# A change to a kernel

A Trainium2 kernel in Tile. Each change is traced through the code before it is run; then its result is given, and at the end why.

## The kernel

This version passes the check below. Parts that the changes do not touch are left out, as marked.

~~~python
from contextlib import ExitStack
import concourse.bass as bass
import concourse.tile as tile
from concourse import mybir
from concourse.masks import make_identity
from concourse._compat import with_exitstack
FP = mybir.dt.float32
AF = mybir.ActivationFunctionType
ALU = mybir.AluOpType
AX = mybir.AxisListType
PSUM = bass.MemoryType.PSUM
P = 128
NEG = -1.0e30
def steps(*gens):
    for g in gens:
        yield from g
@with_exitstack
def hybrid_block_kernel(ctx: ExitStack, tc: tile.TileContext, ins: dict, out: bass.AP):
    nc = tc.nc
    x = ins["x"]
    B, C, HW = x.shape
    W = 64
    NC = C // P
    TB = 512
    NT = TB // P
    NBI = HW // TB
    NB = B * NBI
    E = ins["w1b"].shape[0]
    WIN = 64
    GRP = C // 32
    SCALE = float(C) ** -0.5
    EPS = 1e-5
    XBUFS = 3
    TBUFS = 4
    XW = TB + 2 * W
    AHEAD = NBI
    FETCH = 2
    I32, U32 = mybir.dt.int32, mybir.dt.uint32
    ENG = mybir.EngineType
    GROUPS = (*[2] * 13, *[1] * 6)
    assert sum(GROUPS) == NB
    first_of = [sum(GROUPS[:k]) for k in range(len(GROUPS))]
    where = [(k, j) for k, n in enumerate(GROUPS) for j in range(n)]
    U = 2
    UP = U * P
    slots_of = [2 * n * TB // UP for n in GROUPS]
    slots_of[0] -= E - 1
    slots_of[-1] += 2 * (E - 1)
    assert slots_of[0] > 0
    first_slot = [sum(slots_of[:k]) for k in range(len(GROUPS) + 1)]
    SLOTS = max(slots_of)
    N = B * HW
    ROOM = N + UP
    RW = C + 2 * E
    IN_RANGE = "a slot's expert and row are computed on the chip from counts of a known sum"
    const = ctx.enter_context(tc.tile_pool(name="const", bufs=1))
    xsp = ctx.enter_context(tc.tile_pool(name="xsp", bufs=3))
    xp = ctx.enter_context(tc.tile_pool(name="xp", bufs=XBUFS))
    xtp = ctx.enter_context(tc.tile_pool(name="xtp", bufs=TBUFS))
    vp = ctx.enter_context(tc.tile_pool(name="vp", bufs=3))
    w1p = ctx.enter_context(tc.tile_pool(name="w1p", bufs=1))
    w2p = ctx.enter_context(tc.tile_pool(name="w2p", bufs=2))
    w3p = ctx.enter_context(tc.tile_pool(name="w3p", bufs=3))
    w4p = ctx.enter_context(tc.tile_pool(name="w4p", bufs=4))
    rowp = ctx.enter_context(tc.tile_pool(name="rowp", bufs=7))
    w1sp = ctx.enter_context(tc.tile_pool(name="w1sp", bufs=3))
    hbm = ctx.enter_context(tc.tile_pool(name="hbm", bufs=1, space=bass.MemoryType.DRAM))
    ps_a = ctx.enter_context(tc.tile_pool(name="ps_a", bufs=5, space=PSUM))
    ps_s = ctx.enter_context(tc.tile_pool(name="ps_s", bufs=3, space=PSUM))
    xt, xT = {}, {}
    def load_x(g):
        if g >= NB:
            return
        b, i = divmod(g, NBI)
        t = xp.tile([P, NC, XW], FP, tag="x", name=f"x_{g}")
        lo, hi = max(0, i * TB - W), min(HW, i * TB + TB + W)
        at = lo - (i * TB - W)
        nc.sync.dma_start(
            t[:, :, at : at + hi - lo], x[b, :, lo:hi].rearrange("(c p) n -> p c n", p=P)
        )
        xt[g] = t
    def load_xT(g):
        if g >= NB:
            return
        b, i = divmod(g, NBI)
        t = xtp.tile([P, NT, C], FP, tag="xT", name=f"xT_{g}")
        nc.sync.dma_start(
            t, ins["xT"][b, i * TB : (i + 1) * TB, :].rearrange("(t p) c -> p t c", p=P)
        )
        xT[g] = t
    xs_of, stats = {}, {}
    def load_xs(g):
        if g >= NB:
            return
        b, i = divmod(g, NBI)
        pool, tag = (xtp, "xT") if g < NBI and g % 3 else (xsp, "xs")
        t = pool.tile([P, NC, TB], FP, tag=tag, name=f"xs_{g}")
        nc.sync.dma_start(
            t, x[b, :, i * TB : (i + 1) * TB].rearrange("(c p) n -> p c n", p=P)
        )
        xs_of[g] = t
    def channel_stats(g):
        if g >= NB:
            return
        b, i = divmod(g, NBI)
        t = xs_of.pop(g)
        if i == 0:
            stats[b] = w2p.tile([P, NC, NBI, 6], FP, tag="stats", name=f"stats_{b}")
        for c in range(NC):
            inst = nc.vector.bn_stats(stats[b][:, c, i, :], t[:, c, :])
            if b:
                tc.keep_in_program_order(inst)
# ... lines 113 to 117 left out
    def load_const(name, shape, src):
        t = const.tile(shape, FP, tag=name, name=name)
        nc.scalar.dma_start(t, src)
        return t
    def proj_w(*names):
        t = w2p.tile([P, len(names), NC, C], FP, tag="xc", name=names[0])
        for n, name in enumerate(names):
            nc.scalar.dma_start(t[:, n], ins[name].rearrange("(c p) o -> p c o", p=P))
        return (t[:, n] for n in range(len(names)))
# ... lines 127 to 129 left out
    outb = const.tile([P, C], FP, tag="outb", name="outb")
    nc.scalar.dma_start(outb, ins["bo"].partition_broadcast(P))
    A = ins["WpT"].shape[1]
    wpr = const.tile([P, NC, A + E], FP, tag="wpr", name="wpr")
# ... lines 134 to 138 left out
    w1b = const.tile([P, E, F1 + NC], FP, tag="w1b", name="w1b")
    w2 = const.tile([P, E, NC, C], FP, tag="w2", name="w2")
    b2b = const.tile([P, E, C], FP, tag="b2b", name="b2b")
    def load_experts():
        nc.sync.dma_start(w1b, ins["w1b"].rearrange("e p n -> p e n"))
        for e in range(E):
            nc.sync.dma_start(w2[:, e], ins["w2"][e].rearrange("(c p) f -> p c f", p=P))
        nc.sync.dma_start(b2b, ins["b2"].partition_broadcast(P))
    ident = const.tile([P, P], FP, tag="ident", name="ident")
    make_identity(nc, ident)
    nhalf = const.tile([P, 4], FP, tag="nhalf", name="nhalf")
    nc.gpsimd.memset(nhalf, -0.5)
    gavg = const.tile([P, P], FP, tag="gavg", name="gavg")
# ... lines 152 to 155 left out
        base=0, pattern=[[-GRP, P // GRP], [0, GRP]], channel_multiplier=1,
# ... lines 157 to 159 left out
        base=GRP - 1, pattern=[[GRP, P // GRP], [0, GRP]], channel_multiplier=-1,
    )
    NK = 4 * W
    mask = const.tile([P, NK], FP, tag="mask", name="mask")
    nc.gpsimd.memset(mask, NEG)
    pads = const.tile([P, 3], FP, tag="pads", name="pads")
# ... lines 166 to 182 left out
    for n in range(4):
        t = const.tile([P, NK + 3], FP, tag=f"logits_{n}", name=f"logits_{n}")
        nc.gpsimd.tensor_copy(t[:, NK:], pads)
        logits.append(t)
    band = const.tile([P, P], FP, tag="band", name="band")
# ... lines 188 to 190 left out
        base=0, pattern=[[1, P]], channel_multiplier=-1,
    )
    nc.gpsimd.affine_select(
        out=band, in_=band, compare_op=ALU.is_ge, fill=0.0,
        base=WIN - 1, pattern=[[-1, P]], channel_multiplier=1,
    )
    bandl = const.tile([P, WIN], FP, tag="bandl", name="bandl")
    nc.gpsimd.memset(bandl, 1.0)
    nc.gpsimd.affine_select(
        out=bandl[0:WIN], in_=bandl[0:WIN], compare_op=ALU.is_ge, fill=0.0,
        base=0, pattern=[[1, WIN]], channel_multiplier=-1,
    )
    nc.gpsimd.affine_select(
        out=bandl[WIN:P], in_=bandl[WIN:P], compare_op=ALU.is_ge, fill=0.0,
        base=-1, pattern=[[-1, WIN]], channel_multiplier=1,
    )
    before_ = const.tile([P, P], FP, tag="before", name="before")
    nc.gpsimd.memset(before_, 1.0)
    nc.gpsimd.affine_select(
        out=before_, in_=before_, compare_op=ALU.is_gt, fill=0.0,
        base=0, pattern=[[1, P]], channel_multiplier=-1,
    )
    ones = const.tile([P, P], FP, tag="ones", name="ones")
    nc.gpsimd.memset(ones, 1.0)
    def iota(name, shape, pattern, base=0, by_partition=0):
        t = const.tile(shape, FP, tag=name, name=name)
        nc.gpsimd.iota(
            t, pattern=pattern, base=base, channel_multiplier=by_partition,
            allow_small_or_imprecise_dtypes=True,
        )
        return t
    favour = iota("favour", [P, NT, E], [[0, NT], [-1, E]], base=E)
    region = iota("region", [P, E], [[ROOM, E]])
    place = iota("place", [P, NT], [[P, NT]], by_partition=1)
    upto = const.tile([1, E, E], FP, tag="upto", name="upto")
    nc.gpsimd.memset(upto, 1.0)
    nc.gpsimd.affine_select(
        out=upto, in_=upto, compare_op=ALU.is_ge, fill=0.0,
        base=0, pattern=[[1, E], [-1, E]], channel_multiplier=0,
    )
    slot_no = iota("slot_no", [1, SLOTS], [[1, SLOTS]])
    slot_row = iota("slot_row", [1, SLOTS], [[UP, SLOTS]])
    given = const.tile([1, E], FP, tag="given", name="given")
    nc.gpsimd.memset(given, 0.0)
    base = const.tile([1, E + 1], FP, tag="base", name="base")
    nc.gpsimd.memset(base, float(E * ROOM))
    blank = const.tile([P, U, RW], FP, tag="blank", name="blank")
    nc.gpsimd.memset(blank, 0.0)
    nc.vector.tensor_scalar_add(
        blank[:, :, C + E :].bitcast(U32), place[:, 0:U].unsqueeze(2).to_broadcast([P, U, E]),
        float(N),
    )
    rows_in = hbm.tile([E * ROOM + UP, RW], FP, tag="rows_in", name="rows_in")
    def rows_at(at):
        return rows_in[bass.ds(at, UP), :].rearrange("(t p) r -> p t r", p=P)
    nc.sync.dma_start(rows_at(E * ROOM), blank)
    stored = [
        nc.sync.dma_start(
            out[N:, :].rearrange("(t p) c -> p t c", p=P), blank[:, :, 0:C]
        ).ins
    ]
    def rsqrt(out_, var, eps, n, name):
        ve = w4p.tile([P, 4], FP, tag="ve", name=f"ve_{name}")
        nc.vector.tensor_scalar_add(ve[:, :n], var, eps)
        nc.gpsimd.tensor_tensor(out_, ve[:, :n], nhalf[:, :n], ALU.pow)
    def rsqrt_v(out_, var, eps, n, name):
        def four(tag, dtype=FP):
            return w4p.tile([P, 4], dtype, tag=tag, name=f"{tag}_{name}")[:, :n]
        ve, guess, t = four("nve"), four("guess", I32), four("nt")
        nc.vector.tensor_scalar_add(ve, var, eps)
        nc.vector.tensor_single_scalar(guess, ve.bitcast(I32), 1, op=ALU.arith_shift_right)
        nc.vector.tensor_scalar(guess, guess, -1.0, float(0x5F3759DF), ALU.mult, ALU.add)
        y = guess.bitcast(FP)
        for last in (False, False, True):
            nc.vector.tensor_mul(t, y, y)
            nc.vector.scalar_tensor_tensor(t, t, -0.5, ve, ALU.mult, ALU.mult)
            new = out_ if last else y
            nc.vector.scalar_tensor_tensor(new, t, 1.5, y, ALU.add, ALU.mult)
    qk = const.tile([P, NC, C], FP, tag="qk", name="qk")
    qb = const.tile([P, NC], FP, tag="qb", name="qb")
    vo = const.tile([P, NC, C + 1], FP, tag="vo", name="vo")
    qbk = const.tile([P, 1], FP, tag="qbk", name="qbk")
    bqb = w3p.tile([P, 2, NC, P], FP, tag="xl_tok", name="bqb")
    for ci in range(NC):
        nc.gpsimd.tensor_copy(bqb[:, 0, ci, :], bq[:, ci : ci + 1].to_broadcast([P, P]))
        nc.gpsimd.tensor_copy(bqb[:, 1, ci, :], bv[:, ci : ci + 1].to_broadcast([P, P]))
    def product(dst, pairs, n, name):
        ps = ps_a.tile([P, n], FP, tag="a", name=f"pw_{name}")
        for k, (lhsT, rhs) in enumerate(pairs):
            nc.tensor.matmul(ps, lhsT, rhs, start=(k == 0), stop=(k == NC - 1))
        return ps
    for c in range(NC):
        cols = slice(c * P, (c + 1) * P)
        both = range(NC)
# ... lines 285 to 296 left out
    mean_c = const.tile([P, P], FP, tag="mean_c", name="mean_c")
# ... lines 298 to 302 left out
    def image_norm(b):
        mv = w2p.tile([P, NC, 2], FP, tag="imv", name=f"imv_{b}")
        for c in range(NC):
            nc.vector.bn_aggr(mv[:, c, :], stats[b][:, c].rearrange("p i s -> p (i s)"))
        mean = w2p.tile([P, NC], FP, tag="imean", name=f"imean_{b}")
        nc.vector.tensor_copy(mean, mv[:, :, 0])
        gm = ps_a.tile([P, NC], FP, tag="a", name=f"gm_{b}")
        nc.tensor.matmul(gm, gavg, mean, start=True, stop=True)
        spread = w2p.tile([P, NC], FP, tag="ispread", name=f"ispread_{b}")
# ... lines 312 to 314 left out
        gv = ps_a.tile([P, NC], FP, tag="a", name=f"gv_{b}")
        nc.tensor.matmul(gv, gavg, spread, start=True, stop=True)
        vc = w2p.tile([P, NC], FP, tag="ivc", name=f"ivc_{b}")
        nc.vector.scalar_tensor_tensor(vc, gv, EPS, mv[:, :, 1], ALU.mult, ALU.add)
        rc = w2p.tile([P, NC], FP, tag="irc", name=f"irc_{b}")
# ... lines 320 to 322 left out
    def produce(g):
# ... lines 324 to 342 left out
        v = vp.tile([P, NT, C + 1], FP, tag="v", name=f"v_{g}")
        vt[g] = v
        if i == 0:
            v0[b] = w1p.tile([P, C + 1], FP, tag="v0", name=f"v0_{b}")
        for j in range(0 if i == 0 else 1, NT + 1):
            ps = ps_a.tile([P, C + 1], FP, tag="a", name=f"psv_{g}_{j}")
# ... lines 349 to 357 left out
        first = v0[b] if i == 0 else vt[g - 1][:, NT - 1, :]
        qdotb = w2p.tile([P, NT], FP, tag="qdotb", name=f"qdotb_{g}")
        ct[g] = qdotb
        H = P // 2
# ... lines 362 to 368 left out
        q = w2p.tile([P, NC, TB], FP, tag="q", name=f"q_{g}")
        qt[g] = q
        for co in range(NC):
            ps = ps_a.tile([P, TB], FP, tag="a", name=f"psq_{g}_{co}")
            for ci in range(NC):
                nc.tensor.matmul(
                    ps, qk[:, ci, co * P : (co + 1) * P], t[:, ci, W : W + TB],
                    start=(ci == 0), stop=(ci == NC - 1),
                )
            nc.scalar.activation(q[:, co, :], ps, AF.Identity, bias=qb[:, co : co + 1])
            if co == NC - 1:
                tc.keep_in_program_order(nc.vector.tensor_add(
                    xT[g], xT[g], outb.unsqueeze(1).to_broadcast([P, NT, C])
                ))
            yield
    def token_norm(srcs, name, rsqrt=rsqrt):
        mv = w2p.tile([P, NT, 2], FP, tag="tmv", name=f"tmv_{name}")
        for t, src in enumerate(srcs):
            st = w4p.tile([P, 6], FP, tag="tst", name=f"tst_{name}_{t}")
            nc.vector.bn_stats(st, src)
            nc.vector.bn_aggr(mv[:, t, :], st)
        rstd = w2p.tile([P, NT], FP, tag="trstd", name=f"trstd_{name}")
        rsqrt(rstd, mv[:, :, 1], 1e-5, NT, name)
        return mv, rstd
    wxs, sums, table, norm1 = {}, {}, {}, {}
    hots, chosens, tokens = {}, {}, {}
    dispatched = {k: [] for k in range(len(GROUPS))}
    latest = []
    def paced(inst):
        if latest:
            tc.add_manual_dep(
                inst.ins, latest[-1].name,
                mybir.DependencyInfo(mybir.DependencyClass.Sync, mybir.DependencyReason.DATA),
                reason="pace of the indirect transfers",
            )
        return inst
    def attend(g):
        if g >= NB:
            return
        b, i = divmod(g, NBI)
        t_, v, q, x1T = xn.pop(g), vt[g], qt.pop(g), xT[g]
        first = v0[b] if i == 0 else vt[g - 1][:, NT - 1, :]
        def softmax(pair):
            top = w4p.tile([P, 2], FP, tag="stop", name=f"stop_{g}_{pair}")
            rows = []
            for u in range(2):
                t = pair + u
                ps = ps_a.tile([P, NK], FP, tag="a", name=f"pss_{g}_{t}")
                for ci in range(NC):
                    nc.tensor.matmul(
                        ps, q[:, ci, t * P : (t + 1) * P], t_[:, ci, t * P : t * P + NK],
                        start=(ci == 0), stop=(ci == NC - 1),
# ... lines 421 to 430 left out
            pe = w2p.tile([P, 2, NK + 3], FP, tag="pe", name=f"pe_{g}_{pair}")
            den = w4p.tile([P, 2], FP, tag="den", name=f"den_{g}_{pair}")
# ... lines 433 to 439 left out
        def apply(pair, pe, den):
            pt = ps_a.tile([P, 2, 2, P], FP, tag="a", name=f"ptp_{g}_{pair}")
# ... lines 442 to 444 left out
            pT = w2p.tile([P, 2, 2, P], FP, tag="pT", name=f"pT_{g}_{pair}")
            latest.append(nc.scalar.copy(pT, pt).ins)
            yield
            ps = ps_a.tile([P, 2, C], FP, tag="a", name=f"psc_{g}_{pair}")
# ... lines 449 to 468 left out
        norm1[g] = token_norm([x1T[:, t, :] for t in range(NT)], f"a{g}")
    def tail(g):
# ... lines 471 to 474 left out
        xc = w2p.tile([P, NC, TB], FP, tag="xc", name=f"xc_{g}")
        for c in range(NC):
            pt = ps_a.tile([P, TB], FP, tag="a", name=f"ptx_{g}_{c}")
            for t in range(NT):
                nc.tensor.transpose(
                    pt[:, t * P : (t + 1) * P], x1T[:, t, c * P : (c + 1) * P], ident
                )
            nc.scalar.copy(xc[:, c, :], pt)
        yield
        mv, rstd = norm1.pop(g)
        pj = w2p.tile([P, NT, A], FP, tag="pj", name=f"pj_{g}")
        y8 = w2p.tile([P, NT, E], FP, tag="y8", name=f"y8_{g}")
        for pair in range(0, NT, 2):
            ps = ps_a.tile([P, 2, A + E], FP, tag="a", name=f"psp_{g}_{pair}")
            for u in range(2):
                t = pair + u
                for ci in range(NC):
                    nc.tensor.matmul(
                        ps[:, u, :], xc[:, ci, t * P : (t + 1) * P], wpr[:, ci, :],
                        start=(ci == 0), stop=(ci == NC - 1),
                    )
            for u in range(2):
                t = pair + u
                nc.vector.scalar_tensor_tensor(
                    pj[:, t, :], ps[:, u, 0:A], rstd[:, t : t + 1], bp, ALU.mult, ALU.add
                )
            nc.vector.tensor_copy(y8[:, pair : pair + 2, :], ps[:, :, A:])
            yield
        nc.scalar.activation(pj, pj, AF.Tanh)
        nc.vector.tensor_mul(pj, pj, wg.unsqueeze(1).to_broadcast([P, NT, A]))
        z = w2p.tile([P, NT], FP, tag="z", name=f"z_{g}")
        nc.vector.tensor_reduce(z, pj, AX.X, ALU.add)
        yield
        wx = w2p.tile([P, NT, C + 1 + E], FP, tag="wx", name=f"wx_{g}")
        wxs[g] = wx
        nc.scalar.activation(z, z, AF.Exp, scale=-1.0)
        nc.vector.tensor_scalar_add(z, z, 1.0)
        nc.vector.reciprocal(wx[:, :, C], z)
        gr = w2p.tile([P, NT], FP, tag="gr", name=f"gr_{g}")
        nc.vector.tensor_mul(gr, wx[:, :, C], rstd)
        for t in range(NT):
            nc.vector.tensor_scalar(
                wx[:, t, 0:C], x1T[:, t, :], mv[:, t, 0:1], gr[:, t : t + 1],
                ALU.subtract, ALU.mult,
            )
        nc.vector.tensor_mul(
            wx[:, :, C + 1 :], y8, gr.unsqueeze(2).to_broadcast([P, NT, E])
        )
        yield
        wl = w1p.tile([P, NT, C + 1 + E], FP, tag="wl", name=f"wl_{g}")
        if i == 0:
            nc.vector.memset(wl[WIN:P, 0, :], 0.0)
        else:
            nc.scalar.copy(wl[WIN:P, 0, :], wxs[g - 1][WIN:P, NT - 1, :])
        nc.scalar.copy(wl[WIN:P, 1:NT, :], wx[WIN:P, 0 : NT - 1, :])
        nc.scalar.copy(wl[0:WIN], wx[0:WIN])
        yield
        t2 = x1T
        lg = w2p.tile([P, NT, E], FP, tag="lg", name=f"lg_{g}")
        for t in range(NT):
            ps = ps_a.tile([P, C + 1 + E], FP, tag="a", name=f"psw_{g}_{t}")
            nc.tensor.matmul(ps[0:WIN], bandl, wl[:, t, :], start=True, stop=True)
            nc.tensor.matmul(ps[WIN:P], band[:, WIN:P], wx[:, t, :], start=True, stop=True)
            rden = w4p.tile([P, 1], FP, tag="rden", name=f"rden_{g}_{t}")
            nc.vector.reciprocal(rden, ps[:, C : C + 1])
            nc.vector.scalar_tensor_tensor(
                t2[:, t, :], ps[:, 0:C], rden, x1T[:, t, :], ALU.mult, ALU.add
            )
            nc.vector.scalar_tensor_tensor(
                lg[:, t, :], ps[:, C + 1 :], rden, y8[:, t, :], ALU.mult, ALU.add
            )
            if t == 1:
                yield
        mv, rstd = token_norm([t2[:, t, :] for t in range(NT)], f"f{g}", rsqrt_v)
        tok = w3p.tile([P, NT, RW], FP, tag="xl_tok", name=f"tok_{g}")
        for t in range(NT):
            nc.vector.tensor_scalar(
                tok[:, t, 0:C], t2[:, t, :], mv[:, t, 0:1], rstd[:, t : t + 1],
                ALU.subtract, ALU.mult,
            )
        scale = w2p.tile([P, 2, NT], FP, tag="scale", name=f"scale_{g}")
        nc.vector.tensor_scalar_add(scale[:, 0, :], rstd, 1.0)
        nc.vector.scalar_tensor_tensor(
            scale[:, 1, :], mv[:, :, 0], -1.0, rstd, ALU.mult, ALU.mult
        )
        for t in range(NT):
# ... lines 561 to 566 left out
        ).ins
        tc.declare_no_dep(inst, group="adds", reason="sums of other blocks' rows")
        tc.add_to_no_dep_group("stores", inst)
        stored.append(inst)
        load_xT(g + TBUFS)
        yield
        all_e = [P, NT, E]
        hot = hots[g] = w2p.tile([P, 2, NT, E], FP, tag="hot", name=f"hot_{g}")
        comb = w2p.tile([P, 2, NT], FP, tag="comb", name=f"comb_{g}")
        best = w2p.tile([P, 2, NT], FP, tag="best", name=f"best_{g}")
        for c in range(2):
            nc.vector.tensor_reduce(best[:, c, :], lg, AX.X, ALU.max)
            at = w2p.tile(all_e, FP, tag="at", name=f"at_{g}_{c}")
            nc.vector.tensor_tensor(
                at, lg, best[:, c, :].unsqueeze(2).to_broadcast(all_e), ALU.is_ge
            )
            nc.vector.tensor_mul(at, at, favour)
            first = w2p.tile([P, NT], FP, tag="first", name=f"first_{g}_{c}")
            nc.vector.tensor_reduce(first, at, AX.X, ALU.max)
            nc.vector.tensor_tensor(
                hot[:, c], at, first.unsqueeze(2).to_broadcast(all_e), ALU.is_equal
            )
            if c == 0:
                nc.vector.scalar_tensor_tensor(lg, hot[:, 0], NEG, lg, ALU.mult, ALU.add)
        diff = w2p.tile([P, NT], FP, tag="diff", name=f"diff_{g}")
        nc.vector.tensor_sub(diff, best[:, 0, :], best[:, 1, :])
        nc.vector.tensor_mul(diff, diff, rstd)
        nc.scalar.activation(diff, diff, AF.Tanh, scale=0.5)
        nc.vector.tensor_scalar(comb[:, 0, :], diff, 0.5, 0.5, ALU.mult, ALU.add)
        nc.vector.tensor_scalar(comb[:, 1, :], diff, -0.5, 0.5, ALU.mult, ALU.add)
        chosen = w2p.tile([P, NT, E], FP, tag="chosen", name=f"chosen_{g}")
        nc.vector.tensor_add(chosen, hot[:, 0], hot[:, 1])
        weight = w2p.tile([P, 2, NT, E], FP, tag="weight", name=f"weight_{g}")
        nc.vector.tensor_mul(
            weight, hot, comb.unsqueeze(3).to_broadcast([P, 2, NT, E])
        )
        nc.vector.tensor_add(tok[:, :, C : C + E], weight[:, 0], weight[:, 1])
        nc.vector.tensor_scalar_add(
            tok[:, :, C + E :].bitcast(U32), place.unsqueeze(2).to_broadcast([P, NT, E]),
            float(g * TB),
        )
        chosens[g] = chosen
        tokens[g] = tok
        yield
    def ranks(g):
        if not 0 <= g < NB:
            return
        k, j = where[g]
        n_blocks = GROUPS[k]
        hot = hots.pop(g)
        chosen, tok = chosens.pop(g), tokens.pop(g)
        yield
        yield
        psk = ps_a.tile([P, 2, NT, E], FP, tag="a", name=f"psk2_{g}")
        flat = chosen.rearrange("p t e -> p (t e)")
        nc.tensor.matmul(
            psk[:, 0].rearrange("p t e -> p (t e)"), before_, flat, start=True, stop=True
        )
        nc.tensor.matmul(
            psk[:, 1].rearrange("p t e -> p (t e)"), ones, flat, start=True, stop=True
        )
        so_far = w2p.tile([P, NT + 1, E], FP, tag="so_far", name=f"so_far_{g}")
        nc.vector.tensor_copy(so_far[:, 0, :], region if g == 0 else sums[g - 1][:, NT, :])
        for t in range(NT):
            nc.vector.tensor_add(so_far[:, t + 1, :], so_far[:, t, :], psk[:, 1, t, :])
        sums[g] = so_far
        row = w2p.tile([P, NT, E], FP, tag="row", name=f"row_{g}")
        nc.vector.tensor_add(row, psk[:, 0], so_far[:, 0:NT, :])
        own = w2p.tile([P, 2, NT, E], FP, tag="own", name=f"own_{g}")
        nc.vector.tensor_mul(own, hot, row.unsqueeze(1).to_broadcast([P, 2, NT, E]))
        rowf = w2p.tile([P, 2, NT], FP, tag="rowf", name=f"rowf_{g}")
        nc.vector.tensor_reduce(rowf, own, AX.X, ALU.add)
        rows = w3p.tile([P, 2, NT], U32, tag="rows", name=f"rows_{g}")
        nc.vector.tensor_copy(rows, rowf)
        yield
        def dispatch(inst):
            for i in range(k + 1):
                tc.declare_no_dep(
                    inst, group=f"dispatch_{i}", reason="no two tokens have one row"
                )
            tc.declare_no_dep(inst, group="fetch", reason="fetched rows are not written again")
            tc.add_to_no_dep_group(f"dispatch_{k}", inst)
            dispatched[k].append(inst)
            return inst
        def give(t, c):
            return nc.gpsimd.indirect_dma_start(
                out=rows_in[:, :],
                out_offset=bass.IndirectOffsetOnAxis(ap=rows[:, c, t : t + 1], axis=0),
                in_=tok[:, t, :], in_offset=None,
            )
        for t in range(NT):
            for c in range(2):
                if not first_of[3] <= g < NB - 2:
                    give_rows(0, k)
                    dispatch(paced(give(t, c)).ins)
                else:
                    waiting.append((k, lambda t=t, c=c: in_turn(
                        dispatch(give(t, c).ins), adds[-1:], given_rows
                    )))
            yield
        if j < n_blocks - 1:
            return
        n_slots, final = slots_of[k], g == NB - 1
        if final:
            pad = w2p.tile([1, E], I32, tag="pad", name=f"pad_{k}")
            nc.vector.tensor_copy(pad, so_far[0:1, NT, :])
            for e in range(E):
                at = nc.values_load(
                    pad[0:1, e : e + 1], engines=[ENG.SP], min_val=0, max_val=E * ROOM - UP,
                    skip_runtime_bounds_check_because=IN_RANGE,
                )
                dispatch(nc.sync.dma_start(rows_at(at), blank).ins)
            yield
        def small(name, shape=(1, E), dtype=FP):
            return w1p.tile(list(shape), dtype, tag=name, name=f"{name}_{k}")
        full = small("full", dtype=I32)
        nc.vector.scalar_tensor_tensor(
            full, so_far[0:1, NT, :], float(UP - 1) if final else 0.0, region[0:1],
            ALU.add, ALU.subtract,
        )
        nc.vector.tensor_single_scalar(full, full, UP.bit_length() - 1, op=ALU.arith_shift_right)
        slots, ends, end, start = small("slots"), small("ends", (1, E, E)), small("end"), small("start")
        nc.vector.tensor_copy(slots, full)
        nc.vector.tensor_sub(slots, slots, given)
        nc.vector.tensor_mul(ends, upto, slots.unsqueeze(1).to_broadcast([1, E, E]))
        nc.vector.tensor_reduce(end, ends, AX.X, ALU.add)
        nc.vector.tensor_sub(start, end, slots)
        step = small("step")
        nc.vector.tensor_sub(base[:, 0:E], given, start)
        nc.vector.scalar_tensor_tensor(
            base[:, 0:E], base[:, 0:E], float(UP), region[0:1], ALU.mult, ALU.add
        )
        nc.vector.tensor_sub(step, base[:, 1:], base[:, 0:E])
        yield
        nc.vector.tensor_scalar(start, start, -1.0, float(n_slots), ALU.mult, ALU.add)
        nc.vector.scalar_tensor_tensor(start, start, 0.0, slots, ALU.max, ALU.min)
        nc.vector.tensor_add(given, given, start)
        by_e = [1, n_slots, E]
        past = w1p.tile([1, SLOTS, E], FP, tag="past", name=f"past_{k}")[:, 0:n_slots]
        nc.vector.tensor_tensor(
            past, slot_no[:, 0:n_slots].unsqueeze(2).to_broadcast(by_e),
            end.unsqueeze(1).to_broadcast(by_e), ALU.is_ge,
        )
        which = small("which", (1, SLOTS))[:, 0:n_slots]
        nc.vector.tensor_reduce(which, past, AX.X, ALU.add)
        tab = table[k] = w3p.tile([1, 2, SLOTS], I32, tag="tab", name=f"tab_{k}")
        nc.vector.tensor_scalar_min(tab[:, 0, 0:n_slots], which, float(E - 1))
        yield
        nc.vector.tensor_mul(past, past, step.unsqueeze(1).to_broadcast(by_e))
        first_row = small("first_row", (1, SLOTS))[:, 0:n_slots]
        nc.vector.tensor_reduce(first_row, past, AX.X, ALU.add)
        nc.vector.scalar_tensor_tensor(
            first_row, first_row, base[:, 0:1], slot_row[:, 0:n_slots], ALU.add, ALU.add
        )
        nc.vector.tensor_scalar_min(tab[:, 1, 0:n_slots], first_row, float(E * ROOM))
        ready.append(k)
        yield
    ready = []
    adds = []
    waiting, given_rows = [], []
    def in_turn(inst, others, own):
        for d in others:
            tc.add_manual_dep(
                inst, d.name,
                mybir.DependencyInfo(
                    mybir.DependencyClass.NoSync, mybir.DependencyReason.SCHED_ONLY
                ),
                reason="order of the indirect transfers",
            )
        own.append(inst)
    def give_rows(n, k=None):
        while waiting and (n > 0 or k is not None and waiting[0][0] <= k):
            waiting.pop(0)[1]()
            n -= 1
    def experts():
        total = first_slot[-1]
        of = [(k, n) for k in range(len(GROUPS)) for n in range(slots_of[k])]
        def load(m, what, engines, most):
            k, n = of[m]
            return nc.values_load(
                table[k][0:1, what, n : n + 1], engines=list(engines), min_val=0,
                max_val=most, skip_runtime_bounds_check_because=IN_RANGE,
            )
        def expert_of(m, engines=(ENG.PE, ENG.DVE)):
            return load(m, 0, engines, E - 1)
        def fetch(m):
# ... lines 753 to 756 left out
            xs = rowp.tile([P, U, RW], FP, tag="xs", name=f"sx_{m}")
# ... lines 758 to 763 left out
            for d in dispatched[k]:
                tc.add_manual_dep(
# ... lines 766 to 770 left out
        def matrix(m):
            e = expert_of(m, [ENG.Activation])
            w1s = w1sp.tile([P, F1 + NC], FP, tag="w1s", name=f"w1s_{m}")
            nc.scalar.copy(w1s, w1b[:, e, :])
            return w1s
        def pixels(m, xs):
            pt = ps_s.tile([P, NC, UP], FP, tag="s", name=f"ptx_{m}")
            for c in range(NC):
                for t in range(U):
                    nc.tensor.transpose(
                        pt[:, c, t * P : (t + 1) * P], xs[:, t, c * P : (c + 1) * P], ident
                    )
            xc = w2p.tile([P, NC, UP], FP, tag="sxc", name=f"xc_{m}")
            nc.scalar.copy(xc, pt)
            return xc
        def hidden(m, w1s, xc):
            ps = ps_s.tile([P, NC, UP], FP, tag="s", name=f"psh_{m}")
            for f in range(NC):
                for ci in range(NC):
                    o = ci * C + f * P
                    nc.tensor.matmul(
                        ps[:, f, :], w1s[:, o : o + P], xc[:, ci, :],
                        start=(ci == 0), stop=(ci == NC - 1),
                    )
            h = w2p.tile([P, NC, UP], FP, tag="sh", name=f"h_{m}")
            for f in range(NC):
                inst = nc.scalar.activation(
                    h[:, f, :], ps[:, f, :], AF.Gelu, bias=w1s[:, F1 + f : F1 + f + 1]
                )
            latest.append(inst.ins)
            return h
        def output(m, e, h, xs):
            ps = ps_s.tile([P, U, C], FP, tag="s", name=f"psy_{m}")
            ys = xs[:, :, 0:C]
            done[m] = xs
            for t in range(U):
                for f in range(NC):
                    nc.tensor.matmul(
                        ps[:, t, :], h[:, f, t * P : (t + 1) * P], w2[:, e, f, :],
                        start=(f == 0), stop=(f == NC - 1),
                    )
                nc.vector.tensor_add(ys[:, t, :], ps[:, t, :], b2b[:, e, :])
                nc.vector.tensor_scalar_mul(
                    ys[:, t, :], ys[:, t, :], xs[:, t, bass.ds(e + C, 1)]
                )
                yield
        def add(m, xs):
            k, n = of[m]
            behind = adds[-U:]
            if n == 0:
                at = 1 + sum(GROUPS[:k])
                behind = behind + stored[0 if k == 0 else at : at + GROUPS[k]]
            for t in range(U):
                inst = nc.gpsimd.indirect_dma_start(
                    out=out, out_offset=bass.IndirectOffsetOnAxis(
                        ap=xs[:, t, C + E : C + E + 1].bitcast(U32), axis=0
                    ),
                    in_=xs[:, t, 0:C], in_offset=None, compute_op=ALU.add,
                ).ins
                tc.declare_no_dep(
                    inst, group="stores", keep=behind, reason="rows of a later group's blocks"
                )
                tc.declare_no_dep(
                    inst, group="adds", keep=behind, reason="behind the slot before, no other"
                )
                for d in behind:
                    tc.add_manual_dep(
                        inst, d.name,
                        mybir.DependencyInfo(
                            mybir.DependencyClass.Sync, mybir.DependencyReason.DATA
                        ),
                        reason="sums of one row",
                    )
                tc.add_to_no_dep_group("adds", inst)
                in_turn(inst, given_rows[-2:], [])
                adds.append(inst)
            give_rows(2)
        raw = {m: fetch(m) for m in range(FETCH)}
# ... lines 849 to 866 left out
    STEPS, LAG = {NB: 14, NB + 1: 8}, 0.35
    begins = [at + 2 + LAG for at in first_of[1:]] + [NB + 2.0]
    knots = [(at, max(0, n - FETCH - 1)) for at, n in zip(begins, first_slot)]
    stream, done = experts(), 0
    def follow(at):
        nonlocal done
        due = 0
        for (a, m), (b, n) in zip(knots, knots[1:]):
            if at >= a:
                due = m + (n - m) * min(1.0, (at - a) / (b - a))
        while done < 2 * U * due:
            done += 1
            next(stream, None)
# ... lines 880 to 897 left out
def kernel(**inputs):
# ... lines 899 to 901 left out
    def chunks(v):
        return np.moveaxis(v.reshape(*v.shape[:-1], -1, P), -1, 0)
    x = np.asarray(inputs["x"])
    B, C, H, W = x.shape
# ... lines 906 to 928 left out
    }
    nc = bacc.Bacc("TRN2", target_bir_lowering=False, num_devices=1)
    arrays, aps = {}, {}
    for name, a in laid.items():
        a = np.ascontiguousarray(a)
        arrays[f"in_{name}"] = a
        aps[name] = nc.dram_tensor(f"in_{name}", a.shape, FP, kind="ExternalInput").ap()
    out = nc.dram_tensor("out", (B * H * W + 2 * P, C), FP, kind="ExternalOutput").ap()
    with tile.TileContext(nc) as tc:
        hybrid_block_kernel(tc, aps, out)
    r = run_bass_kernel_spmd(nc, [arrays], core_ids=[0])
    return np.moveaxis(r.results[0]["out"][: B * H * W].reshape(B, H, W, C), -1, 1)
~~~

## The check

Each version is built for the chip and then run in the instruction-level simulator with its race detector on. The run must end, and the outputs must be finite and agree with the reference within bounds. A version can fail by a data race, a semaphore race, a deadlock, NaN or inf, wrong values, a read of memory that it has not written, or a refusal by the build. The simulator fills memory that was never written with NaN and refuses most reads of bytes that still belong to an earlier tile. Tile gives a tile its slot at its first write; tiles of one tag take their slots in the order in which the code first writes them, while other ready work may be reordered; a deadlock over slots is found when the kernel is built. The race detector takes semaphore waits and drains, with what follows from them, as order. Queue order serves between TensorE's matmuls and transposes, except in the row-tile case below; on another engine it does not order a compute instruction's write after an earlier compute instruction's read, whatever the distance. It also counts as data races, when nothing orders them, two engines on one PSUM bank and 32-partition quadrant, reads included; two matmuls from different row tiles of one tiling mode into one bank and quadrant; and two Pool instructions in which different Q7 cores both read or both write the same 16 partitions, the cores being counted from each operand's start partition. A wait on an engine's compute instruction covers its earlier compute instructions. Most reads of SBUF or PSUM bytes last written under another tensor's name are refused, padding included.

## Change 1, to the kernel above

~~~diff
--- before.py
+++ after.py
@@ -37,20 +37,22 @@
     FETCH = 2
     I32, U32 = mybir.dt.int32, mybir.dt.uint32
     ENG = mybir.EngineType
-    GROUPS = (*[2] * 13, *[1] * 6)
+    GROUPS = (3, *[2] * 11, *[1] * 7)
     assert sum(GROUPS) == NB
     first_of = [sum(GROUPS[:k]) for k in range(len(GROUPS))]
     where = [(k, j) for k, n in enumerate(GROUPS) for j in range(n)]
     U = 2
     UP = U * P
     slots_of = [2 * n * TB // UP for n in GROUPS]
-    slots_of[0] -= E - 1
-    slots_of[-1] += 2 * (E - 1)
+    slots_of[0] -= E
+    slots_of[-1] += 2 * E
     assert slots_of[0] > 0
     first_slot = [sum(slots_of[:k]) for k in range(len(GROUPS) + 1)]
     SLOTS = max(slots_of)
     N = B * HW
-    ROOM = N + UP
+    PAD = P + E
+    ROOM = N // 2 + 2 * P
+    HALF = E * ROOM + P
     RW = C + 2 * E
     IN_RANGE = "a slot's expert and row are computed on the chip from counts of a known sum"
     const = ctx.enter_context(tc.tile_pool(name="const", bufs=1))
@@ -220,7 +222,12 @@
         )
         return t
     favour = iota("favour", [P, NT, E], [[0, NT], [-1, E]], base=E)
-    region = iota("region", [P, E], [[ROOM, E]])
+    region = const.tile([P, U, E], FP, tag="region", name="region")
+    for k in range(U):
+        nc.gpsimd.iota(
+            region[:, k, :], pattern=[[ROOM, E]], base=k * HALF, channel_multiplier=0,
+            allow_small_or_imprecise_dtypes=True,
+        )
     place = iota("place", [P, NT], [[P, NT]], by_partition=1)
     upto = const.tile([1, E, E], FP, tag="upto", name="upto")
     nc.gpsimd.memset(upto, 1.0)
@@ -229,7 +236,7 @@
         base=0, pattern=[[1, E], [-1, E]], channel_multiplier=0,
     )
     slot_no = iota("slot_no", [1, SLOTS], [[1, SLOTS]])
-    slot_row = iota("slot_row", [1, SLOTS], [[UP, SLOTS]])
+    slot_row = iota("slot_row", [1, SLOTS], [[P, SLOTS]])
     given = const.tile([1, E], FP, tag="given", name="given")
     nc.gpsimd.memset(given, 0.0)
     base = const.tile([1, E + 1], FP, tag="base", name="base")
@@ -240,13 +247,14 @@
         blank[:, :, C + E :].bitcast(U32), place[:, 0:U].unsqueeze(2).to_broadcast([P, U, E]),
         float(N),
     )
-    rows_in = hbm.tile([E * ROOM + UP, RW], FP, tag="rows_in", name="rows_in")
+    rows_in = hbm.tile([U * HALF, RW], FP, tag="rows_in", name="rows_in")
     def rows_at(at):
-        return rows_in[bass.ds(at, UP), :].rearrange("(t p) r -> p t r", p=P)
+        return rows_in.rearrange("(t n) r -> n t r", t=U)[bass.ds(at, P)]
     nc.sync.dma_start(rows_at(E * ROOM), blank)
     stored = [
         nc.sync.dma_start(
-            out[N:, :].rearrange("(t p) c -> p t c", p=P), blank[:, :, 0:C]
+            out[N:, :].rearrange("(t p) c -> p t c", p=P),
+            blank[:, 0:1, 0:C].to_broadcast([P, 2 * U, C]),
         ).ins
     ]
     def rsqrt(out_, var, eps, n, name):
@@ -390,8 +398,12 @@
         rstd = w2p.tile([P, NT], FP, tag="trstd", name=f"trstd_{name}")
         rsqrt(rstd, mv[:, :, 1], 1e-5, NT, name)
         return mv, rstd
-    wxs, sums, table, norm1 = {}, {}, {}, {}
-    hots, chosens, tokens = {}, {}, {}
+    wl = const.tile([P, NT + 1, C + 1 + E], FP, tag="wl", name="wl")
+    sums, table, norm1 = {}, {}, {}
+    hots, chosens, tokens, pairs_of = {}, {}, {}, {}
+    PAIRS = E * (E - 1) // 2
+    earlier = const.tile([P, PAIRS], FP, tag="earlier", name="earlier")
+    nc.vector.memset(earlier, 0.0)
     dispatched = {k: [] for k in range(len(GROUPS))}
     latest = []
     def paced(inst):
@@ -505,8 +517,7 @@
         z = w2p.tile([P, NT], FP, tag="z", name=f"z_{g}")
         nc.vector.tensor_reduce(z, pj, AX.X, ALU.add)
         yield
-        wx = w2p.tile([P, NT, C + 1 + E], FP, tag="wx", name=f"wx_{g}")
-        wxs[g] = wx
+        wx = w1p.tile([P, NT, C + 1 + E], FP, tag="wx", name=f"wx_{g}")
         nc.scalar.activation(z, z, AF.Exp, scale=-1.0)
         nc.vector.tensor_scalar_add(z, z, 1.0)
         nc.vector.reciprocal(wx[:, :, C], z)
@@ -521,13 +532,12 @@
             wx[:, :, C + 1 :], y8, gr.unsqueeze(2).to_broadcast([P, NT, E])
         )
         yield
-        wl = w1p.tile([P, NT, C + 1 + E], FP, tag="wl", name=f"wl_{g}")
         if i == 0:
             nc.vector.memset(wl[WIN:P, 0, :], 0.0)
         else:
-            nc.scalar.copy(wl[WIN:P, 0, :], wxs[g - 1][WIN:P, NT - 1, :])
-        nc.scalar.copy(wl[WIN:P, 1:NT, :], wx[WIN:P, 0 : NT - 1, :])
-        nc.scalar.copy(wl[0:WIN], wx[0:WIN])
+            nc.scalar.copy(wl[WIN:P, 0, :], wl[WIN:P, NT, :])
+        nc.scalar.copy(wl[WIN:P, 1:, :], wx[WIN:P])
+        nc.scalar.copy(wl[0:WIN, 0:NT, :], wx[0:WIN])
         yield
         t2 = x1T
         lg = w2p.tile([P, NT, E], FP, tag="lg", name=f"lg_{g}")
@@ -594,8 +604,24 @@
         nc.scalar.activation(diff, diff, AF.Tanh, scale=0.5)
         nc.vector.tensor_scalar(comb[:, 0, :], diff, 0.5, 0.5, ALU.mult, ALU.add)
         nc.vector.tensor_scalar(comb[:, 1, :], diff, -0.5, 0.5, ALU.mult, ALU.add)
-        chosen = w2p.tile([P, NT, E], FP, tag="chosen", name=f"chosen_{g}")
-        nc.vector.tensor_add(chosen, hot[:, 0], hot[:, 1])
+        chosen = w2p.tile([P, NT, 2, E], FP, tag="chosen", name=f"chosen_{g}")
+        nc.vector.tensor_add(
+            chosen, *(hot[:, c].unsqueeze(2).to_broadcast([P, NT, 2, E]) for c in range(2))
+        )
+        both = w2p.tile([P, NT, PAIRS], FP, tag="both", name=f"both_{g}")
+        H, D = E // 2, E // 2 - 1
+        at = chosen[:, :, 0, :]
+        ahead = bass.AP(at.tensor, at.offset + 1, [*at.ap[0:2], [1, D], [1, E]])
+        nc.vector.tensor_mul(
+            both[:, :, 0 : D * E].rearrange("p t (d e) -> p t d e", e=E),
+            at.unsqueeze(2).to_broadcast([P, NT, D, E]), ahead,
+        )
+        nc.vector.tensor_mul(both[:, :, D * E :], at[:, :, 0:H], at[:, :, H:])
+        upto_t = w2p.tile([P, NT + 1, PAIRS], FP, tag="upto_t", name=f"upto_t_{g}")
+        nc.vector.memset(upto_t[:, 0, :], 0.0)
+        for t in range(NT):
+            nc.vector.tensor_add(upto_t[:, t + 1, :], upto_t[:, t, :], both[:, t, :])
+        pairs_of[g] = both, upto_t
         weight = w2p.tile([P, 2, NT, E], FP, tag="weight", name=f"weight_{g}")
         nc.vector.tensor_mul(
             weight, hot, comb.unsqueeze(3).to_broadcast([P, 2, NT, E])
@@ -615,25 +641,59 @@
         n_blocks = GROUPS[k]
         hot = hots.pop(g)
         chosen, tok = chosens.pop(g), tokens.pop(g)
-        yield
-        yield
-        psk = ps_a.tile([P, 2, NT, E], FP, tag="a", name=f"psk2_{g}")
-        flat = chosen.rearrange("p t e -> p (t e)")
-        nc.tensor.matmul(
-            psk[:, 0].rearrange("p t e -> p (t e)"), before_, flat, start=True, stop=True
-        )
-        nc.tensor.matmul(
-            psk[:, 1].rearrange("p t e -> p (t e)"), ones, flat, start=True, stop=True
-        )
-        so_far = w2p.tile([P, NT + 1, E], FP, tag="so_far", name=f"so_far_{g}")
-        nc.vector.tensor_copy(so_far[:, 0, :], region if g == 0 else sums[g - 1][:, NT, :])
+        if g == NB - 1:
+            zeros = w2p.tile([P, NC, TB], FP, tag="q", name="zeros")
+            nc.vector.memset(zeros[:, :, 0:RW], 0.0)
+            nc.vector.tensor_scalar_add(
+                zeros[:, :, C + E : RW].bitcast(U32),
+                place[:, 0:U].unsqueeze(2).to_broadcast([P, U, E]), float(N + UP),
+            )
+        yield
+        both, upto_t = pairs_of.pop(g)
+        psr = ps_a.tile([P, PAIRS], FP, tag="a", name=f"psk0_{g}")
+        nc.tensor.matmul(psr, ones, earlier, start=True, stop=False)
+        nc.tensor.matmul(psr, before_, upto_t[:, NT, :], start=False, stop=True)
+        yield
+        nc.vector.tensor_add(earlier, earlier, upto_t[:, NT, :])
+        seen = w1p.tile([P, NT, PAIRS], FP, tag="seen", name=f"seen_{g}")
+        nc.vector.tensor_add(
+            seen, upto_t[:, 0:NT, :], psr.unsqueeze(1).to_broadcast([P, NT, PAIRS])
+        )
+        nc.vector.tensor_mul(seen, seen, both)
+        odd = w2p.tile([P, NT], FP, tag="odd", name=f"odd_{g}")
+        nc.vector.tensor_reduce(odd, seen, AX.X, ALU.add)
+        odd_i = w2p.tile([P, NT], I32, tag="odd_i", name=f"odd_i_{g}")
+        nc.vector.tensor_copy(odd_i, odd)
+        nc.vector.tensor_single_scalar(odd_i, odd_i, 1, op=ALU.bitwise_and)
+        nc.vector.tensor_copy(odd, odd_i)
+        by_colour = w2p.tile([P, NT, U, E], FP, tag="by_colour", name=f"by_colour_{g}")
+        nc.vector.tensor_mul(
+            by_colour[:, :, 1, :], chosen[:, :, 0, :], odd.unsqueeze(2).to_broadcast([P, NT, E])
+        )
+        nc.vector.tensor_sub(by_colour[:, :, 0, :], chosen[:, :, 0, :], by_colour[:, :, 1, :])
+        yield
+        psk = ps_a.tile([P, 2, NT, U * E], FP, tag="a", name=f"psk2_{g}")
+        flat = by_colour.rearrange("p t k e -> p (t k e)")
+        for n, lhsT in enumerate((before_, ones)):
+            nc.tensor.matmul(
+                psk[:, n].rearrange("p t e -> p (t e)"), lhsT, flat, start=True, stop=True
+            )
+        so_far = w2p.tile([P, NT + 1, U * E], FP, tag="so_far", name=f"so_far_{g}")
+        nc.vector.tensor_copy(
+            so_far[:, 0, :],
+            sums[g - 1][:, NT, :] if g else region.rearrange("p k e -> p (k e)"),
+        )
         for t in range(NT):
             nc.vector.tensor_add(so_far[:, t + 1, :], so_far[:, t, :], psk[:, 1, t, :])
         sums[g] = so_far
-        row = w2p.tile([P, NT, E], FP, tag="row", name=f"row_{g}")
+        row = w2p.tile([P, NT, U * E], FP, tag="row", name=f"row_{g}")
         nc.vector.tensor_add(row, psk[:, 0], so_far[:, 0:NT, :])
+        nc.vector.tensor_mul(row, row, by_colour.rearrange("p t k e -> p t (k e)"))
+        nc.vector.tensor_add(row[:, :, 0:E], row[:, :, 0:E], row[:, :, E:])
         own = w2p.tile([P, 2, NT, E], FP, tag="own", name=f"own_{g}")
-        nc.vector.tensor_mul(own, hot, row.unsqueeze(1).to_broadcast([P, 2, NT, E]))
+        nc.vector.tensor_mul(
+            own, hot, row[:, :, 0:E].unsqueeze(1).to_broadcast([P, 2, NT, E])
+        )
         rowf = w2p.tile([P, 2, NT], FP, tag="rowf", name=f"rowf_{g}")
         nc.vector.tensor_reduce(rowf, own, AX.X, ALU.add)
         rows = w3p.tile([P, 2, NT], U32, tag="rows", name=f"rows_{g}")
@@ -668,23 +728,32 @@
             return
         n_slots, final = slots_of[k], g == NB - 1
         if final:
-            pad = w2p.tile([1, E], I32, tag="pad", name=f"pad_{k}")
+            pad = w2p.tile([1, U * E], I32, tag="pad", name=f"pad_{k}")
             nc.vector.tensor_copy(pad, so_far[0:1, NT, :])
-            for e in range(E):
+            H = PAD // U
+            for e in range(U * E):
                 at = nc.values_load(
-                    pad[0:1, e : e + 1], engines=[ENG.SP], min_val=0, max_val=E * ROOM - UP,
+                    pad[0:1, e : e + 1], engines=[ENG.SP], min_val=0, max_val=U * HALF - PAD,
                     skip_runtime_bounds_check_because=IN_RANGE,
                 )
-                dispatch(nc.sync.dma_start(rows_at(at), blank).ins)
+                dispatch(nc.sync.dma_start(
+                    rows_in[bass.ds(at, PAD), :].rearrange("(t p) r -> p t r", p=H),
+                    (blank, zeros[:, :, 0:RW])[e // E][0:H],
+                ).ins)
             yield
         def small(name, shape=(1, E), dtype=FP):
             return w1p.tile(list(shape), dtype, tag=name, name=f"{name}_{k}")
+        count = small("count", (1, U, E))
+        nc.vector.scalar_tensor_tensor(
+            count.rearrange("p k e -> p (k e)"), so_far[0:1, NT, :],
+            float(P - 1) if final else 0.0, region[0:1].rearrange("p k e -> p (k e)"),
+            ALU.add, ALU.subtract,
+        )
         full = small("full", dtype=I32)
-        nc.vector.scalar_tensor_tensor(
-            full, so_far[0:1, NT, :], float(UP - 1) if final else 0.0, region[0:1],
-            ALU.add, ALU.subtract,
-        )
-        nc.vector.tensor_single_scalar(full, full, UP.bit_length() - 1, op=ALU.arith_shift_right)
+        nc.vector.tensor_tensor(
+            full, count[:, 0], count[:, 1], ALU.max if final else ALU.min
+        )
+        nc.vector.tensor_single_scalar(full, full, P.bit_length() - 1, op=ALU.arith_shift_right)
         slots, ends, end, start = small("slots"), small("ends", (1, E, E)), small("end"), small("start")
         nc.vector.tensor_copy(slots, full)
         nc.vector.tensor_sub(slots, slots, given)
@@ -694,7 +763,7 @@
         step = small("step")
         nc.vector.tensor_sub(base[:, 0:E], given, start)
         nc.vector.scalar_tensor_tensor(
-            base[:, 0:E], base[:, 0:E], float(UP), region[0:1], ALU.mult, ALU.add
+            base[:, 0:E], base[:, 0:E], float(P), region[0:1, 0], ALU.mult, ALU.add
         )
         nc.vector.tensor_sub(step, base[:, 1:], base[:, 0:E])
         yield
@@ -816,11 +885,10 @@
                 yield
         def add(m, xs):
             k, n = of[m]
-            behind = adds[-U:]
-            if n == 0:
-                at = 1 + sum(GROUPS[:k])
-                behind = behind + stored[0 if k == 0 else at : at + GROUPS[k]]
+            at = 1 + sum(GROUPS[:k])
+            first = stored[0 if k == 0 else at : at + GROUPS[k]] if n == 0 else []
             for t in range(U):
+                behind = adds[-U:][:1] + first
                 inst = nc.gpsimd.indirect_dma_start(
                     out=out, out_offset=bass.IndirectOffsetOnAxis(
                         ap=xs[:, t, C + E : C + E + 1].bitcast(U32), axis=0
@@ -933,7 +1001,7 @@
         a = np.ascontiguousarray(a)
         arrays[f"in_{name}"] = a
         aps[name] = nc.dram_tensor(f"in_{name}", a.shape, FP, kind="ExternalInput").ap()
-    out = nc.dram_tensor("out", (B * H * W + 2 * P, C), FP, kind="ExternalOutput").ap()
+    out = nc.dram_tensor("out", (B * H * W + 4 * P, C), FP, kind="ExternalOutput").ap()
     with tile.TileContext(nc) as tc:
         hybrid_block_kernel(tc, aps, out)
     r = run_bass_kernel_spmd(nc, [arrays], core_ids=[0])
~~~

### Trace

1. Hunks in order.
- `GROUPS` becomes 3, eleven 2s, seven 1s; `slots_of` margins become E and 2E; new `PAD`, `ROOM`, `HALF`.
- `region` becomes [P, U, E] from two iotas; `slot_row` steps by P.
- `rows_in` becomes two halves of `HALF` rows; `rows_at` takes P rows from each half; the blank store into `out[N:]` covers 4P rows.
- `wl` moves to `const` with NT+1 columns; new `earlier`; `wx` moves to `w1p`.
- `chosen` gains a doubled axis; new `both`, `upto_t`, hand-built AP `ahead`.
- `ranks`: new `zeros` (tag "q"), `psr` (ps_a tag "a"), `seen`, `odd`, `by_colour`; wider `psk`, `so_far`, `row`; one more yield.
- Final padding: 2E DMAs of `PAD` rows; `count`, min or max, shift by 7.
- `add`: `behind` shrinks to one earlier add; `out` grows to N+4P rows.

2. Sizes. C=256, NC=2, NT=4, NB=32, N=16384. E is not printed; `slots_of[0] > 0` with the old 8-(E-1) bounds it at 8, and E=8 is assumed. Then RW=272, PAIRS=28, PAD=136, ROOM=8448, HALF=67712. GROUPS sums to 3+22+7=32. Slots: 4, 8 (eleven times), 4 (six times), 20; total 136.

3. `wl`. Does a copy read unwritten bytes? At i=0 the memset writes `wl[64:128,0]`, and `wl[WIN:P, 1:, :]` writes columns 1..4. At i>0 `wl[WIN:P, NT, :]` was written by the previous tail, and it is read before the next copy overwrites it; both copies name the same tile, so Tile orders them. `wl[0:64,4]` is never written, and the matmuls read only t<4. `wx` has no reader outside its own tail now, so one slot is enough.

4. `ahead`. `at.ap[0:2]` keeps the partition dim and the step of 16. The address is 1+d+e for d<3, e<8, at most 10, inside the row. The Trainium skill, "SBUF — State Buffer", says later dims step along the same partition, which is what this pattern intends. Distances 1..3 give 24 pairs and `at[0:4]*at[4:8]` gives 4, so each token sets exactly one of 28.

5. `psr`. The matmul with `start=True` writes [128,28], the second accumulates in the same tile, and it occupies its own bank. `earlier` is memset to 0, read by the matmul, then updated on VectorE under Tile's dependency. The rank is earlier blocks, plus lower partitions, plus earlier t in the partition: a strict numbering within each pair. `seen` takes one PSUM input. `psr` is held across one yield; the driver is left out, and one slot of five is held. `psk` is 2·4·16·4=512 bytes. `bitwise_and` runs int32 to int32, like the shifts on `full`.

6. Rows. Colours alternate within a pair, so an expert's two counts differ by at most its 7 pairs, with colour 0 ahead. A count is at most (16384+7)/2=8195, plus PAD is 8331, under ROOM. Both choices of a token share one colour, so a token always sits in half t=colour.

7. Padding. The slots read ceil(max/128)·128 rows per half. The smaller colour needs at most 127+7=134 blank rows, and PAD=136 covers them. The destination with p=68 is [68,2,272], matching `blank[0:H]` and `zeros[:, :, 0:RW][0:H]` since NC=U=2. The largest `at` is at most HALF+7·ROOM+8195, under `U*HALF-PAD`. `zeros` is written over 0:RW before its read, and only that range is read. It takes a "q" slot at g=31, after the last `produce` tile of that tag is issued.

8. Slot supply. After group 0 there are 3072 assignments; the sum of min counts is at least (3072-56)/2=1508. The sum of floors is at least (1508-8·127)/128=3.84, so 4, equal to `slots_of[0]`. Later groups add 512 to the min sum per block, 4 slots, matching. At the end the need is at most (16384+28+1016)/128=136.2, so 136, which equals the total. Spare slots occur whenever the need is below 136.

9. Spare slots. `tensor_scalar_min(..., float(E * ROOM))` sends them to `rows_at(E * ROOM)`: rows E·ROOM.. of each half, the last P rows of HALF. The opening DMA writes `blank[:,0]` into half 0 and `blank[:,1]` into half 1. Their target indices are N+p and N+128+p. So half 1 of a spare slot adds into `out` rows N+128..N+255.

10. Pad targets. Colour 0 pad rows 0..67 come from `blank[0:68,0]`, indices N..N+67. Rows 68..135 come from `blank[0:68,1]`, indices N+128..N+195. Colour 1 pads use `zeros`, indices N+256.. and N+384.., which is a separate range. Half 0 of a slot therefore adds into N+128+p whenever that expert's colour 0 tail reads more than 68 pad rows. Step 9 shows half 1 of spare slots writing the same rows.

11. Order of the adds. `behind = adds[-U:][:1] + first` is computed inside the t loop. For add(m,0), `adds` ends (m-1,0),(m-1,1), giving (m-1,0). For add(m,1), it ends (m-1,1),(m,0), giving (m-1,1). There are two independent chains. `declare_no_dep(inst, group="adds", keep=behind)` drops every other edge, and `in_turn` adds NoSync edges only. Real tokens stay in one chain by step 6, so they are ordered. Rows N+128..N+195 are not: add(m,0) of an expert's last slot with more than 68 pad rows, and add(m',1) of a spare slot, both read-modify-write them. The Trainium skill, "DMA: Bandwidth & Descriptors", says the same queue does not order two DMAs and an accumulating DMA needs the earlier one's semaphore.

12. Does the overlap occur, and does anything else order it? With eight experts, the chance that none has more than 68 pad rows is near 0.54^8, under 1%. The expected need is about 128+4=132, leaving about 4 spare slots, placed after expert 7's last slot. An indirect order exists through `rowp` (7 slots): the fetch of m' reuses the slot of m'-7 and waits for its adds. In the final group of 20 slots about 16 are real, roughly two per expert. The first spare slot is then within 6 slots of the last slots of about three experts, and one of those exceeding 68 pad rows is likely, near 85%. `fetch` and the loop of `experts` are partly left out; no printed line joins the two chains. Both sides add zero, so values are unaffected.

13. Within one add, can an index repeat? A colour 0 slot reading pad rows 0..127 sees N..N+67 and N+128..N+187, all distinct. The `first` stores are kept by both t, and `stored[0]` precedes both chains through group 0.

14. Space. `wl` grows by 1060 bytes, `wx` drops a slot of 4240 bytes, and the new small tiles add about 4 KiB; the net is near zero.

15. Weighing. Shapes, coverage and slot counts close, and no build refusal shows in the printed lines. The open fault is two accumulate DMAs in different chains on `out` rows N+128..N+195, late in the run. It depends on the routing counts but is likely. The forecast is a DRAM data race.

Verdict before the run: it fails with a data race (chance of passing: 35 in 100).

### Result

The version passed the check.

## Why change 1 passed

A near version failed with a data race:

~~~text
RaceCondition: Single-core race (core 0)
READ(out) without proper synchronization with prior op WRITE(out) that updates DMASW0_49 to 992, but this READ only waited on DMASW0_49 >= 976. Both are SDMA packets (numbered per (queue, engine) ring, over the whole run, in the order their producers registered them): prior is packet #488 on SWDGE queue 0 (qPoolDynamic) engine 8; current is packet #489 on SWDGE queue 0 (qPoolDynamic) engine 8: same ring (engine 8), but no packet from #488 up to (not including) #489 carries DMB, and a bit on the later packet itself orders nothing before it. Remedy: DMB on the earlier packet (or one between them [cut]
[cut]
~~~

From that version to this one:

~~~diff
--- before.py
+++ after.py
@@ -254,5 +254,6 @@
     stored = [
         nc.sync.dma_start(
-            out[N:, :].rearrange("(t p) c -> p t c", p=P), blank[:, :, 0:C]
+            out[N:, :].rearrange("(t p) c -> p t c", p=P),
+            blank[:, 0:1, 0:C].to_broadcast([P, 2 * U, C]),
         ).ins
     ]
@@ -641,4 +642,11 @@
         hot = hots.pop(g)
         chosen, tok = chosens.pop(g), tokens.pop(g)
+        if g == NB - 1:
+            zeros = w2p.tile([P, NC, TB], FP, tag="q", name="zeros")
+            nc.vector.memset(zeros[:, :, 0:RW], 0.0)
+            nc.vector.tensor_scalar_add(
+                zeros[:, :, C + E : RW].bitcast(U32),
+                place[:, 0:U].unsqueeze(2).to_broadcast([P, U, E]), float(N + UP),
+            )
         yield
         both, upto_t = pairs_of.pop(g)
@@ -730,5 +738,6 @@
                 )
                 dispatch(nc.sync.dma_start(
-                    rows_in[bass.ds(at, PAD), :].rearrange("(t p) r -> p t r", p=H), blank[0:H]
+                    rows_in[bass.ds(at, PAD), :].rearrange("(t p) r -> p t r", p=H),
+                    (blank, zeros[:, :, 0:RW])[e // E][0:H],
                 ).ins)
             yield
@@ -993,5 +1002,5 @@
         arrays[f"in_{name}"] = a
         aps[name] = nc.dram_tensor(f"in_{name}", a.shape, FP, kind="ExternalInput").ap()
-    out = nc.dram_tensor("out", (B * H * W + 2 * P, C), FP, kind="ExternalOutput").ap()
+    out = nc.dram_tensor("out", (B * H * W + 4 * P, C), FP, kind="ExternalOutput").ap()
     with tile.TileContext(nc) as tc:
         hybrid_block_kernel(tc, aps, out)
~~~

The exposed place is `behind = adds[-U:][:1] + first`: of the earlier adds, each accumulating DMA after slot 0 waits only for the one of its own half in the slot before. One rule and the row ranges of the code decide the case.

The Trainium skill, "DMA: Bandwidth & Descriptors", says a semaphore wait happens on the issuing sequencer before dispatch. All adds leave the GpSimd queue, so the wait of add(m+1,0) on add(m,0) also holds back add(m+1,1), given the code's issue order, which no printed edge pins. Only neighbouring adds stay unordered: (m,0) with (m,1), and (m,1) with (m+1,0).

The code keeps these disjoint. Real tokens stay in one half. `(blank, zeros[:, :, 0:RW])[e // E][0:H]` sends half 0 padding below N+256 and half 1 padding, through `float(N + UP)`, to N+256 and above; `4 * P` rows and the wider blank store hold them. Spare slots come last and use N+p and N+128+p.

The near version padded both halves from `blank[0:H]`, so neighbouring adds met on the same rows of `out`. The message fits: packets #488 and #489 on one ring, and a wait at 976, one DMA's 16 short of 992. The message prints no rows, but the repair moves only the padding of half 1, so one add of the pair carries that padding. The original kernel was protected by `behind = adds[-U:]` and distinct indices within a slot. The chip is not run.

The trace in hindsight. Steps 11 and 12 went wrong, and step 15 carried their fault into the forecast as "two accumulate DMAs in different chains". Step 11 called the adds "two independent chains", and step 12 said "no printed line joins the two chains". The assumption was that a wait orders only the DMA that carries it. Both halves are issued by `nc.gpsimd.indirect_dma_start` in one `for t in range(U)` loop, so add(m+1,0) waiting for add(m,0) delays every add issued after it. The pair named, add(m,0) and add(m',1) with m' > m, has that wait between them. The search through `rowp` and the 85% figure were beside the point; only neighbouring adds needed comparing, and steps 9 and 10 already held the disjoint ranges.

One small recount: colour 0 is never the smaller count, so it reads at most 127 pad rows. The shared range ends at N+186, not N+195 (steps 11, 15) or N+187 (step 13). The slot counts of step 8 hold for the assumed E=8.

To carry over. When a change thins the waits between accumulating DMAs issued from one queue, list them in issue order, let each wait hold back everything issued after it, and compare destination rows, padding rows included, only for the pairs with no covering wait between them.
